# A change to a kernel

A Trainium2 kernel in raw Bass. Each change is traced through the code before it is run; then its result is given, and at the end why.

## The inputs

From the reference program:

~~~python
kernel_name = 'mk_gps_d2_gnn_r8_40cd40'
~~~

The reference program's inputs, by name, type and shape:

~~~text
x: float32 [1250, 512]
src: int32 [40000]
dst: int32 [40000]
edge_attr_8: float32 [40000, 8]
L0_gnn_Wq: float32 [512, 512]
L0_gnn_bq: float32 [512]
L0_gnn_Wk: float32 [512, 512]
L0_gnn_bk: float32 [512]
L0_gnn_Wv: float32 [512, 512]
L0_gnn_bv: float32 [512]
L0_gnn_Wo: float32 [512, 512]
L0_gnn_bo: float32 [512]
L0_gnn_ln_att_g: float32 [512]
L0_gnn_ln_att_b: float32 [512]
L0_gnn_ln_ff_g: float32 [512]
L0_gnn_ln_ff_b: float32 [512]
L0_gnn_W1: float32 [1024, 512]
L0_gnn_b1: float32 [1024]
L0_gnn_W2: float32 [512, 1024]
L0_gnn_b2: float32 [512]
L0_mix_Wq: float32 [512, 8, 64]
L0_mix_bq: float32 [8, 64]
L0_mix_Wk: float32 [512, 8, 64]
L0_mix_bk: float32 [8, 64]
L0_mix_Wv: float32 [512, 8, 64]
L0_mix_bv: float32 [8, 64]
L0_mix_Wo: float32 [8, 64, 512]
L0_mix_bo: float32 [512]
L0_mix_ln1_scale: float32 [512]
L0_mix_ln1_bias: float32 [512]
L0_mix_W1: float32 [512, 256]
L0_mix_b1: float32 [256]
L0_mix_W2: float32 [256, 512]
L0_mix_b2: float32 [512]
L0_mix_ln2_scale: float32 [512]
L0_mix_ln2_bias: float32 [512]
L0_ffn_ln_g: float32 [512]
L0_ffn_ln_b: float32 [512]
L0_ffn_Wq: float32 [512, 512]
L0_ffn_Wk: float32 [512, 512]
L0_ffn_Wv: float32 [512, 512]
L0_ffn_Wo: float32 [512, 512]
L0_ffn_qn_g: float32 [64]
L0_ffn_kn_g: float32 [64]
L0_ffn_gate_W: float32 [512, 8]
L0_ffn_gate_b: float32 [8]
L0_ffn_W1: float32 [8, 512, 256]
L0_ffn_b1: float32 [8, 256]
L0_ffn_W2: float32 [8, 256, 512]
L0_ffn_b2: float32 [8, 512]
L1_gnn_W_gcn: float32 [512, 512]
L1_gnn_b_gcn: float32 [512]
L1_gnn_W_dense: float32 [512, 512]
L1_gnn_b_dense: float32 [512]
L1_mix_w_qkv: float32 [1536, 512]
L1_mix_w_proj: float32 [512, 512]
L1_mix_b_proj: float32 [512]
L1_mix_w_q: float32 [8, 64]
L1_mix_w_k: float32 [8, 64]
L1_ffn_w_q: float32 [512, 512]
L1_ffn_keys: float32 [8, 256, 2, 32]
L1_ffn_weight_down_embed: float32 [8192, 512]
L1_ffn_weight_up_embed: float32 [8192, 512]
~~~

## The kernel

This version passes the check below. Parts that the changes do not touch are left out, as marked.

~~~python
from contextlib import ExitStack
import concourse.bass as bass
from concourse import mybir
ALU = mybir.AluOpType
ACT = mybir.ActivationFunctionType
AX_X = mybir.AxisListType.X
F32 = mybir.dt.float32
I32 = mybir.dt.int32
U32 = mybir.dt.uint32
BF16 = mybir.dt.bfloat16
F16 = mybir.dt.float16
KEY_HIGH = 2048.0
NODES = 1250
TP = 125
TILES = NODES // TP
C = 512
KC = C // 128
HEADS = 8
DH = C // HEADS
# ... lines 20 to 22 left out
EC = 320
# ... lines 24 to 33 left out
HID = 1024
# ... lines 35 to 46 left out
SLOT = 5120
def gps_two_layers(nc, d):
    ctx = ExitStack()
    with ctx:
# ... lines 51 to 53 left out
        arena = ctx.enter_context(nc.sbuf_tensor("arena", [128, TOP], F32))
        banks = ctx.enter_context(nc.psum_tensor("banks", [128, 8 * BANK], F32))
        class Space:
            def __init__(self, at, end):
                self.at, self.end = at, end
            def take(self, n):
                self.at += n
                assert self.at <= self.end, (self.at, self.end)
                return arena[:, self.at - n:self.at]
        def bank(b, n=1):
            return banks[:, b * BANK:(b + n) * BANK]
# ... lines 65 to 68 left out
        def chunks(flat, n=TP, k=KC):
            return flat[:, 0:k * n].rearrange("p (k n) -> p k n", k=k)
        def tok(t, n=1):
            return slice(t * TP, (t + n) * TP)
        X = rows(arena[:, 0:SLOT])
        XN = rows(arena[:, SLOT:2 * SLOT])
        slot = [arena[:, (2 + i) * SLOT:(3 + i) * SLOT] for i in range(4)]
        BIG = 6 * SLOT
        SMALL = 42480
        const = Space(SMALL, TOP)
# ... lines 79 to 97 left out
        z_rows, z_turned, z_cols = sem("z_ready"), sem("z_transposed"), sem("zT_ready")
        Z_FF, Z_FFN = TILES, 2 * TILES
# ... lines 100 to 151 left out
        def project(dst, xT, w, n=C, k=KC):
            for i in range(k):
                last = nc.tensor.matmul(dst, xT[:, i, :], w[:, i, 0:n], start=(i == 0), stop=(i == k - 1))
            return last
# ... lines 156 to 190 left out
        edge = Space(36864, SMALL)
# ... lines 192 to 203 left out
        early = Space(2 * SLOT, 3 * SLOT)
        bias = early.take(EC * HEADS)
# ... lines 206 to 210 left out
        rest = arena[:, 2 * SLOT:2 * SLOT + EC * ROW]
        FIRST_VALS = PART_TURNS * TC * ROW
        marks = Space(3 * SLOT, 4 * SLOT)
        parts3 = marks.take(EC * PART // 2).bitcast(BF16).rearrange("p (c n) -> p c n", n=PART)
        by_part = parts3[:, :, 0:3 * ROW].rearrange("p c (r w) -> p c r w", w=3)
        top_keys = Space(KEYS_AT, TOP)
# ... lines 217 to 264 left out
        def const_sp(sp):
# ... lines 266 to 268 left out
            sp.dma_start(bias[0:EP, 0:EC * HEADS], d["edge_attr_8"]).then_inc(s_bias, 16)
# ... lines 270 to 307 left out
        def spread_key(dst, c):
            b, k = divmod(c % EC, BLOCK_KEYS)
# ... lines 310 to 322 left out
        def copy_row(act, h):
            n, half = divmod(h, 2)
# ... lines 325 to 335 left out
        def edges_dve(dve):
# ... lines 337 to 362 left out
            by_head = bias[0:EP, 0:EC * HEADS].rearrange("p (c h) -> p h c", h=HEADS)
# ... lines 364 to 373 left out
            flat = bias[0:EP, 0:EC * HEADS].rearrange("p (c h) -> p c h", h=HEADS)
# ... lines 375 to 456 left out
        def edges_act(act):
# ... lines 458 to 462 left out
            act_link(act, nc.scalar.activation(by_edge[:, :, 0:HEADS],
                                               bias[0:EP, :].rearrange("p (c h) -> p c h", h=HEADS), ACT.Exp))
# ... lines 465 to 557 left out
        wm = Space(4 * SLOT, 6 * SLOT)
# ... lines 559 to 564 left out
        space = Space(BUF, KEYS_AT)
# ... lines 566 to 709 left out
        def mix_act(act):
            for t in range(TILES + 1):
# ... lines 712 to 722 left out
                if t >= 1:
                    act.wait_ge(m_tq, t)
                    nc.scalar.activation(qT_m[:, :, tok(t - 1)], chunks(bank(5)[:, :], TP), ACT.Copy).then_inc(m_qT, 1)
# ... lines 726 to 749 left out
            for t in range(TILES):
# ... lines 751 to 753 left out
                for m in range(2):
                    last = nc.scalar.activation(f1_m[t % 2][:, m, :], bank(2 + t % 2)[:, m * TP:(m + 1) * TP],
                                                ACT.Relu, bias=b1_m[:, m:m + 1])
# ... lines 757 to 765 left out
        def mix_pe(pe):
# ... lines 767 to 782 left out
            for t in range(TILES):
# ... lines 784 to 792 left out
                for j, w in enumerate((wq_m, wk_m, wv_m)):
# ... lines 794 to 796 left out
                    project(bank(2 + n % 2)[0:TP, :], xT_m[t % 2], w).then_inc(m_proj, 1)
# ... lines 798 to 813 left out
            def num_den(t):
                if t >= 2:
                    pe.wait_ge(m_att, t - 1)
                for j in range(PAIRS):
                    nc.tensor.matmul(bank(t % 2)[0:TP, j * 128:(j + 1) * 128], qT_m[:, j, tok(t)], kv_m[:, j, :],
# ... lines 819 to 821 left out
                for j in range(PAIRS):
                    last = nc.tensor.matmul(bank(2)[0:TP, 0:8], qT_m[:, j, tok(t)],
# ... lines 824 to 833 left out
            for t in range(TILES):
# ... lines 835 to 847 left out
                project(bank(5 + t % 2)[0:TP, :], xT_m[t % 2], wo_m).then_inc(m_wo, 1)
# ... lines 849 to 860 left out
            def hidden(t):
                pe.wait_ge(m_hT, t + 1)
                if t >= 2:
                    pe.wait_ge(m_r1, t - 1)
                for m in range(2):
                    for k in range(KC):
                        last = nc.tensor.matmul(bank(2 + t % 2)[:, m * TP:(m + 1) * TP],
                                                w1_m[:, k, m * 128:(m + 1) * 128], xT_m[t % 2][:, k, :],
                                                start=(k == 0), stop=(k == KC - 1))
                last.then_inc(m_f1, 1)
# ... lines 871 to 873 left out
            hidden(0)
            for t in range(TILES):
# ... lines 876 to 881 left out
                if t + 1 < TILES:
                    hidden(t + 1)
# ... lines 884 to 886 left out
                project(bank(5 + t % 2)[0:TP, :], f1_m[t % 2], w2_m, k=2).then_inc(m_f2, 1)
# ... lines 888 to 893 left out
        wg = Space(BIG, 36864)
        wq_g, wk_g, wv_g = (chunks(wg.take(KC * C), C) for _ in range(3))
        qT_g, kT_g, V_g = cols(slot[0]), cols(slot[3]), rows(slot[2])
        space = Space(BUF, TOP)
# ... lines 898 to 902 left out
        kept_g = Space(space.at, TOP)
# ... lines 904 to 931 left out
        def copy_shifts(act, b):
            act.wait_ge(g_shift, 3 * b + 2)
            first, n = SHIFT_TILES[b].start, len(SHIFT_TILES[b])
            for s in (0, 64):
                last = nc.scalar.activation(
                    shiftT[s:s + 8, tok(first, n)].rearrange("p (b n) -> p b n", n=TP),
# ... lines 938 to 945 left out
        fold = Space(BIG, 36864)
        dense_left, dense_right, wgd_out = (chunks(fold.take(KC * C), C) for _ in range(3))
        both_bias, bias_out, bg_col = bv_m, bk_m, bq_m[:, 0:KC]
        fold = Space(BUF + 4064, TOP)
        wq_col = fold.take(KC)
        wq_diag = fold.take(KC * HEADS).rearrange("p (k h) -> p k h", h=HEADS)
        fold = Space(TOP - 2 * KC * C - KC * KEYS, TOP)
# ... lines 953 to 1047 left out
        def gnn_act(act):
            act.wait_ge(s_bg, 16 * 2)
            def turned(t):
# ... lines 1051 to 1053 left out
                for k in range(KC):
                    last = nc.scalar.activation(zT_g[t % 2][:, k, :], bank(0)[:, k * TP:(k + 1) * TP],
                                                ACT.Identity, scale=lg_g[:, k:k + 1],
                                                bias=lg_g[:, KC + k:KC + k + 1])
                last.then_inc(z_cols, 1)
# ... lines 1059 to 1064 left out
            for t in range(TILES):
# ... lines 1066 to 1074 left out
                nc.scalar.activation(qT_g[:, :, tok(t)], chunks(bank(5)[:, :], TP), ACT.Copy, scale=DH ** -0.5)
                nc.scalar.activation(kT_g[:, :, tok(t)], chunks(bank(6)[:, :], TP), ACT.Copy).then_inc(g_qkT, 1)
# ... lines 1077 to 1083 left out
        def gnn_pe(pe):
            pe.wait_ge(s_wg, 16 * 3)
            def turn(t):
                pe.wait_ge(z_rows, t + 1)
                if t >= 1:
                    pe.wait_ge(z_cols, t)
                transpose_tile(chunks(bank(0)[:, :], TP), z_g[0:TP, :]).then_inc(z_turned, 1)
# ... lines 1091 to 1097 left out
            turn(0)
# ... lines 1099 to 1104 left out
            for t in range(TILES):
                pe.wait_ge(z_cols, t + 1)
                for j, w in enumerate((wq_g, wk_g, wv_g)):
                    if t >= 1:
                        pe.wait_ge(g_ev, 3 * t - 2 + j)
                    project(bank(2 + j)[0:TP, :], zT_g[t % 2], w).then_inc(g_proj, 1)
                    if j == 0:
                        if t >= 1:
                            sum_repeats(pe, gnn_turns[t - 1][-1])
                        if t + 1 < TILES:
                            turn(t + 1)
# ... lines 1116 to 1132 left out
            for u, (t, j, a, b) in enumerate(MAX_UNITS):
# ... lines 1134 to 1141 left out
                for e in range(2):
                    last = nc.tensor.matmul(unit_banks(u)[:, e, 0:b - a],
                                            qT_g[64 * e:64 * e + 64, j, tok(t)], kT_g[64 * e:64 * e + 64, j, a:b],
# ... lines 1145 to 1158 left out
        w2_g = chunks(slot[3], C, HID // 128)
        space = Space(3 * SLOT, 4 * SLOT)
        psum_g = [space.take(PAIRS * 2 * CHUNK).rearrange("p (j n) -> p j n", j=PAIRS) for _ in range(2)]
        w1_most, w1_last = arena[:, 30600:30600 + 3 * HID], space.take(HID)
        w1_g = [w1_most[:, k * HID:(k + 1) * HID] for k in range(3)] + [w1_last]
        space = Space(33792, SMALL)
# ... lines 1165 to 1173 left out
        space = Space(BUF, BUF + 4616)
# ... lines 1175 to 1200 left out
        def place(m):
            g, r = divmod(m, PER)
            n, h = divmod(r, 2)
            return g, n, h
        def chunk_and_tile(i):
            g, n = divmod(i, HALF)
            late, c = divmod(g, CHUNKS)
# ... lines 1208 to 1220 left out
        def att_sp(sp):
# ... lines 1222 to 1225 left out
            def load_block(i):
# ... lines 1227 to 1232 left out
                for v, w in BLOCK_PARTS:
                    spread(sp, edge_block(i)[0:TP, v:w, :], table[tok(b), c * CHUNK + v:c * CHUNK + w, :], s_tab[i % RING])
            for i in range(RING):
                load_block(i)
            for i in range(BLOCKS):
                c, b = chunk_and_tile(i)
                sp.wait_ge(a_cc, i + 1)
                spread(sp, adj_v[c][:, :, tok(b)], count_g[i % 2][0:TP, :, :], s_adj[i % 2])
# ... lines 1241 to 1248 left out
            sp.dma_start(w2_g.rearrange("p k n -> p (k n)"), d["L0_gnn_W2"]).then_inc(s_wf, 16)
# ... lines 1250 to 1257 left out
        def att_dve(dve):
            def inverse(g):
                dve.wait_ge(a_den, g + 1)
                late, c = divmod(g, CHUNKS)
# ... lines 1262 to 1337 left out
        def att_act(act):
            def copied(g):
                act.wait_ge(a_pv, PER * (g + 1))
                late, c = divmod(g, CHUNKS)
# ... lines 1342 to 1379 left out
        def att_pe(pe):
            pe.wait_ge(s_wo_g, 16)
            def scores(m):
# ... lines 1383 to 1389 left out
                if g < CHUNKS and n == 0 and h == 0:
                    pe.wait_ge(g_shift, 3 * (tok(2 * c + 1).start // TP // 4) + 3)
                for s in range(2):
                    for e in range(2):
                        nc.tensor.matmul(bank(at + e)[0:TP, CHUNK * s:CHUNK * (s + 1)],
                                         kT_g[64 * e:64 * e + 64, 2 * h + s, tok(b)],
# ... lines 1396 to 1413 left out
                        last = nc.tensor.matmul(
                            bank(h)[64 * e:64 * e + 64, CHUNK * s:CHUNK * (s + 1)],
                            V_g[0:TP, b, DH * head:DH * (head + 1)],
                            weights_of(m)[:, CHUNK * (2 * s + e):CHUNK * (2 * s + e + 1)],
                            start=(n == 0 and s == 0), stop=(n == HALF - 1 and s == 1), skip_group_check=True)
                last.then_inc(a_pv, 1)
            def counts(i):
                pe.wait_ge(a_ca, i + 1)
                if i >= 1:
                    pe.wait_ge(a_cc, i)
                for u in range(2):
                    last = nc.tensor.transpose(bank(2)[0:TP, u * TP:(u + 1) * TP],
                                               plain_g[i % 2][0:TP, u * TP:(u + 1) * TP], ident[0:TP, 0:TP])
                last.then_inc(a_ct, 1)
            def denominators(turn):
                pe.wait_ge(a_sum, ADDS * (turn + 1))
                if turn == 0:
                    pe.wait_ge(g_shift, 9)
                if 1 <= turn <= CHUNKS:
                    pe.wait_ge(a_r, turn)
                if turn > CHUNKS:
                    pe.wait_ge(a_x1, 2 * (turn - CHUNKS))
                for a in range(2):
                    for g in range(4):
                        j, e = divmod(4 * a + g, 2)
                        last = nc.tensor.matmul(bank(3)[32 * g:32 * g + 32, 0:CHUNK], eye32[0:TP, 32 * a:32 * a + 32],
                                                psum_g[turn % 2][0:TP, j, CHUNK * e:CHUNK * (e + 1)],
                                                start=(a == 0), stop=(a == 1), tile_position=(0, 32 * g), skip_group_check=True)
                last.then_inc(a_den, 1)
            def spread_inverses(c, half):
                if half == 0:
                    pe.wait_ge(a_r, CHUNKS + c + 1)
                else:
                    pe.wait_ge(a_at, 2 * c + 1)
                for v in range(2):
                    j = 2 * half + v
                    last = nc.tensor.matmul(bank(3)[:, CHUNK * v:CHUNK * (v + 1)], pick8[:, 128 * j:128 * (j + 1)],
                                            rden, start=True, stop=True)
                last.then_inc(a_bc, 1)
            def out(c, u):
                pe.wait_ge(a_at, 2 * c + 2)
                if u == 1:
                    pe.wait_ge(a_x1, 2 * c + 1)
                project(bank(3)[0:TP, :], qT_g[:, :, tok(2 * c + u)], wo_g).then_inc(a_wo, 1)
            scores(0)
            scores(1)
            turn_shifts(pe, 2)
            for n in range(3):
                nc.tensor.matmul(bank(2)[0:TP, :], ident[0:TP, 0:TP], V_g[0:TP, n, :], start=True, stop=True)
            for m in range(UNITS):
                g, n, h = place(m)
                r = m % PER
                if m + 2 < UNITS:
                    scores(m + 2)
                values(m)
                if h == 0:
                    counts(m // 2)
                if g > CHUNKS + 1 and r == OUT[1]:
                    out(g - CHUNKS - 2, 1)
                if g >= 1 and r == DEN:
                    denominators(g - 1)
                if g > CHUNKS:
                    for half in range(2):
                        if r == SPREAD[half]:
                            spread_inverses(g - CHUNKS - 1, half)
                    if r == OUT[0]:
                        out(g - CHUNKS - 1, 0)
            out(CHUNKS - 2, 1)
            unused_products(bank(4), wo_g[:, 0, :], 2)
            denominators(PASSES - 1)
            unused_products(bank(4), wo_g[:, 0, :], 2)
            for half in range(2):
                spread_inverses(CHUNKS - 1, half)
                unused_products(bank(4)[:, 0:C // 2], wo_g[:, 0, 0:C // 2], 1)
            for u in range(2):
                out(CHUNKS - 1, u)
                unused_products(bank(4)[:, 0:C // 2], wo_g[:, 0, 0:C // 2], 1)
            leave_stage(pe, "PE")
        space = Space(BUF, TOP)
        b2_g = space.take(C)
# ... lines 1494 to 1501 stand in the diff
        f_x = sem("ff_added")
        def ff_sp(sp):
            sp.wait_ge(s_stage, 9)
            for b, n in ((b2_g, "b2"), (b1_g, "b1"), (lf_g[:, 0:KC], "ln_ff_g"), (lf_g[:, KC:2 * KC], "ln_ff_b")):
                load(sp, b, "L0_gnn_" + n, s_wf)
        def ff_dve(dve):
            ln_stats_dve(dve, XN, 1e-5, gathered=True)
            dve.wait_ge(s_wf, 16 * 7)
            def z(t):
                if t >= 1:
                    dve.wait_ge(z_turned, Z_FF + t)
                normalize(z_f[0:TP, :], XN[0:TP, t, :], t).then_inc(z_rows, 1)
            z(0)
            z(1)
            z(2)
            for t in range(TILES):
                if t == 0:
                    dve.wait_ge(s_x, X_STORED + 32)
                if t == X_EARLY:
                    dve.wait_ge(s_x, X_STORED + 64)
                link(dve, nc.vector.tensor_tensor(X[0:TP, t, :], X[0:TP, t, :], XN[0:TP, t, :], ALU.add))
                link(dve, nc.vector.tensor_tensor(X[0:TP, t, :], X[0:TP, t, :], b2_g[0:TP, :], ALU.add))
                if t + 3 < TILES:
                    z(t + 3)
                dve.wait_ge(f_o, t + 1)
                nc.vector.tensor_tensor(X[0:TP, t, :], bank(6 + t % 2)[0:TP, :], X[0:TP, t, :],
                                        ALU.add).then_inc(f_x, 1)
                if t >= 1:
                    dve.wait_ge(f_x, t)
                    gather_stats(X, t - 1)
                if t == TILES - 3:
                    fold_dve(dve)
            dve.wait_ge(f_x, TILES)
            leave_stage(dve, "DVE")
        def ff_act(act):
# ... lines 1537 to 1565 stand in the diff
            def turn(t):
                pe.wait_ge(z_rows, Z_FF + t + 1)
# ... lines 1568 to 1598 stand in the diff
        qT_f, kT_f, V_f = cols(slot[0]), cols(slot[1]), rows(slot[2])
        Q_f, K_f = XN, rows(slot[3])
        space = Space(BUF, TOP)
        lg_f = wf.take(2 * KC)
        gain = wf.take(4)
        z_c = space.take(C)
        zT_c = [chunks(space.take(C)) for _ in range(2)]
        sq_c = [space.take(C) for _ in range(2)]
        ss, sr, sa, sv = (space.take(2 * TILES * HEADS) for _ in range(4))
        s_wc = sem("ffn_qkv_weights_loaded")
        c_proj = sem("ffn_projected")
        c_ev = sem("ffn_projection_read")
        c_sq = sem("ffn_squares_ready")
        c_ss = sem("ffn_squares_summed")
        c_sr = sem("ffn_norms_ready")
        c_n = sem("ffn_rows_normalized")
        c_tqk = sem("ffn_qk_transposed")
        c_qkT = sem("ffn_qkT_copied")
        def ffn_sp(sp):
            for w, n in ((wq_f, "Wq"), (wk_f, "Wk"), (wv_f, "Wv"), (wo_f, "Wo")):
                sp.dma_start(w.rearrange("p k n -> p (k n)"), d["L0_ffn_" + n]).then_inc(s_wc, 16)
            for b, n in ((lg_f[:, 0:KC], "ln_g"), (lg_f[:, KC:2 * KC], "ln_b"), (gain[:, 0:1], "qn_g"),
                         (gain[:, 1:2], "kn_g")):
                load(sp, b, "L0_ffn_" + n, s_wc)
        def fold_sp(sp):
            for w, n in ((left_w, "L1_mix_WqT"), (right_w, "L1_ffn_wqT"), (down_w, "L1_ffn_down")):
                sp.dma_start(w.rearrange("p k n -> p (k n)"), d[n]).then_inc(s_fw[1], 16)
            sp.dma_start(wq_col, d["L1_mix_w_q"]).then_inc(s_fw[1], 16)
            sp.wait_ge(f_step, 8)
            sp.dma_start(d["aq"], aq_out).then_inc(s_fold, 16)
            sp.dma_start(d["wqd"], wqd_out).then_inc(s_fold, 16)
        def fold_dve(dve):
            dve.wait_ge(s_fw[1], 16 * 4)
            link(dve, nc.vector.memset(wq_diag, 0.0))
            nc.vector.tensor_copy(wq_diag.rearrange("p k h -> p (k h)")[0:64, 0:KC * HEADS:10], wq_col[0:64, :])
            nc.vector.tensor_copy(wq_diag.rearrange("p k h -> p (k h)")[64:128, 1:KC * HEADS:10],
                                  wq_col[64:128, :]).then_inc(f_step, 1)
        def fold_part(dst, m, left, right):
            for k in range(KC):
                last = nc.tensor.matmul(dst, left[:, k, m * 128:(m + 1) * 128], right[:, k, :],
                                        start=(k == 0), stop=(k == KC - 1))
            return last
        def fold_dense_pe(pe, part):
            if part == 0:
                pe.wait_ge(s_fw[0], 16 * 4)
                for k in range(KC):
                    nc.tensor.matmul(bank(3)[0:1, :], bg_col[:, k:k + 1], dense_right[:, k, :], start=(k == 0), stop=False)
                last = nc.tensor.matmul(bank(3)[0:1, :], ones[0:2, 0:1], both_bias[0:2, :], start=False, stop=True)
            else:
                pe.wait_ge(f_step, part)
                last = fold_part(bank(3), part - 1, dense_left, dense_right)
            last.then_inc(f_part, 1)
        def fold_dense_act(act, part):
            act.wait_ge(f_part, part + 1)
            if part == 0:
                last = nc.scalar.activation(bias_out[0:1, :], bank(3)[0:1, :], ACT.Copy)
            else:
                last = nc.scalar.activation(wgd_out[:, part - 1, :], bank(3), ACT.Copy)
            last.then_inc(f_step, 1)
        def fold_query_pe(pe, between):
            pe.wait_ge(f_step, 6)
            for m in range(KC):
                fold_part(bank(5)[:, m * HEADS:(m + 1) * HEADS], m, left_w, wq_diag)
            for m in range(KC):
                if m == KC // 2:
                    between()
                for k in range(KC):
                    last = nc.tensor.matmul(bank(6 + m // 2)[:, KEYS * (m % 2):KEYS * (m % 2 + 1)],
                                            right_w[:, k, m * 128:(m + 1) * 128], down_w[:, k, :],
                                            start=(k == 0), stop=(k == KC - 1))
            last.then_inc(f_step, 1)
        def fold_query_act(act):
            act.wait_ge(f_step, 7)
            nc.scalar.activation(aq_out, bank(5)[:, 0:KC * HEADS], ACT.Copy)
            nc.scalar.activation(wqd_out, banks[:, 6 * BANK:8 * BANK], ACT.Copy,
                                 scale=1.0 / (1.0 + 1e-5) ** 0.5).then_inc(f_step, 1)
        def ffn_dve(dve):
            ln_stats_dve(dve, X, 1e-5, gathered=True)
            nc.vector.tensor_copy(root[0:TP, :], rstd[0:TP, :])
            link(dve, nc.vector.tensor_tensor(shift_n[0:TP, :], mv[0:TP, :, 1], rstd[0:TP, :], ALU.mult))
# ... lines 1679 to 1728 left out
        def ffn_act(act):
# ... lines 1730 to 1732 left out
            def zT(t):
                act.wait_ge(z_turned, Z_FFN + t + 1)
                if t >= 2:
                    act.wait_ge(c_proj, 3 * t - 3)
                for k in range(KC):
                    last = nc.scalar.activation(zT_c[t % 2][:, k, :], bank(t % 2)[:, k * TP:(k + 1) * TP],
                                                ACT.Identity, scale=lg_f[:, k:k + 1],
                                                bias=lg_f[:, KC + k:KC + k + 1])
                last.then_inc(z_cols, 1)
# ... lines 1742 to 1752 left out
            def turned(t):
                for which in range(2):
                    act.wait_ge(c_tqk, 2 * t + which + 1)
                    nc.scalar.activation((qT_f, kT_f)[which][:, :, tok(t)], chunks(qk_bank(t, which), TP), ACT.Copy,
                                         scale=gain[:, 2 * which:2 * which + 1]).then_inc(c_qkT, 1)
            zT(0)
            fold_query_act(act)
            for t in range(TILES):
# ... lines 1761 to 1764 left out
                if t + 1 < TILES:
                    zT(t + 1)
# ... lines 1767 to 1775 left out
        def ffn_pe(pe):
# ... lines 1777 to 1784 left out
            def turn(t):
                pe.wait_ge(z_rows, Z_FFN + t + 1)
                if t >= 2:
                    pe.wait_ge(z_cols, Z_FFN + t - 1)
                transpose_tile(chunks(bank(t % 2)[:, :], TP), z_c[0:TP, :]).then_inc(z_turned, 1)
            fold_query_pe(pe, lambda: turn(0))
            pe.wait_ge(s_wc, 16 * 8)
            for t in range(TILES):
                pe.wait_ge(z_cols, Z_FFN + t + 1)
                for j, w in enumerate((wq_f, wk_f, wv_f)):
                    if t >= 1:
                        pe.wait_ge(c_ev, 3 * t - 2 + j)
                    project(bank(2 + j)[0:TP, :], zT_c[t % 2], w).then_inc(c_proj, 1)
                    if j == 0 and t + 1 < TILES:
                        turn(t + 1)
# ... lines 1800 to 1806 left out
        space = Space(BUF, TOP)
        S_c = [[space.take(NODES) for _ in range(2)] for _ in range(2)]
        S_c.insert(1, [arena[:, 5 * SLOT + NODES * e:5 * SLOT + NODES * (e + 1)] for e in range(2)])
# ... lines 1810 to 1833 left out
        last_wf = Space(wf.at, SMALL)
# ... lines 1835 to 1839 left out
        gate_rows = [arena[0:EXPERTS, at:at + TP] for at in
                     [SLOT + EXPERTS * FF // 256 * C + 128 * t for t in range(8)] +
                     [5 * SLOT + EXPERTS * FF // 256 * C + C + 128 * t for t in range(2)]]
# ... lines 1843 to 1864 left out
        def gate_logits(pe, t):
# ... lines 1866 to 1868 left out
            for k in range(KC):
                last = nc.tensor.matmul(bank(7)[0:EXPERTS, 0:TP], gw_e[:, k, :], yT[:, k, tok(t)],
                                        start=(k == 0), stop=(k == KC - 1))
            last.then_inc(b_pe, 1)
        def causal_dve(dve):
# ... lines 1874 to 1909 left out
            for p in range(CSTEPS):
                t, j = divmod(p, PAIRS)
# ... lines 1912 to 1922 left out
        def causal_act(act):
            act.wait_ge(s_fold, 16 * 4)
            nc.scalar.activation(st_c[0:1, 63:64], ones[0:1, 0:1], ACT.Exp)
            def exp(p, e):
                t, j = divmod(p, PAIRS)
# ... lines 1928 to 1931 left out
                nc.scalar.activation(b, b, ACT.Exp, bias=nmx_c[p % 2][0:TP, e:e + 1],
# ... lines 1933 to 1949 left out
            def projected(t):
                act.wait_ge(b_pe, 4 * t + PROJECTED)
                nc.scalar.activation(yT[:, :, tok(t)], chunks(bank(7)[:, :], TP), ACT.Copy).then_inc(b_act, 1)
            for e in range(2):
                exp(0, e)
            for p in range(CSTEPS):
                t, j = divmod(p, PAIRS)
# ... lines 1957 to 1971 left out
        def causal_pe(pe):
            def scores(p, i):
                t, j = divmod(p, PAIRS)
# ... lines 1975 to 1978 left out
                for e in range(2):
                    last = nc.tensor.matmul(bank(2 * (n % 2) + e)[0:TP, 0:c1 - c0],
                                            qT_f[64 * e:64 * e + 64, j, tok(t)],
                                            kT_f[64 * e:64 * e + 64, j, c0:c1], start=True, stop=True)
                last.then_inc(b_s, 1)
            def turn(p, i):
                b0, b1 = block_parts[p // PAIRS][i]
                for e in range(2):
                    n = block_at(p) + 2 * i + e
                    pe.wait_ge(b_e, 2 * p + e + 1)
                    if n >= 2:
                        pe.wait_ge(b_pt, n - 1)
                    for b in range(b0, b1):
                        last = nc.tensor.transpose(bank(4 + e)[0:TP, 128 * (b - b0):128 * (b - b0) + TP],
                                                   S_c[p % 3][e][0:TP, b * TP:(b + 1) * TP], ident[0:TP, 0:TP])
                    last.then_inc(b_tp, 1)
            def values(p, i):
                t, j = divmod(p, PAIRS)
# ... lines 1997 to 2029 left out
            for p in range(CSTEPS):
                t, j = divmod(p, PAIRS)
# ... lines 2032 to 2034 left out
                for i in range(3):
                    if i < len(block_parts[t]):
                        turn(p, i)
# ... lines 2038 to 2058 left out
        w1_e = [arena[:, at:at + KC * 4 * FF].rearrange("p (k n) -> p k n", k=KC) for at in (BIG + KC * NODES, 2 * SLOT)]
        w2_e = [arena[:, at:at + NH // 2 * C].rearrange("p (k n) -> p k n", k=NH // 2) for at in (SLOT, 5 * SLOT)]
        space = Space(BUF, TOP)
        b2_e = arena[:, 5 * SLOT + NH // 2 * C:5 * SLOT + NH // 2 * C + C]
# ... lines 2063 to 2093 left out
        def expert_dve(dve):
# ... lines 2095 to 2111 left out
            for n in range(HIDDENS):
                p, e = divmod(n, EXPERTS)
# ... lines 2114 to 2136 left out
        def expert_act(act):
            def gelu(n):
# ... lines 2139 to 2142 left out
                for c in range(2):
                    last = nc.scalar.activation(hT_e[n % HIDDEN_RING][:, c, :], bank(2 + n % 3)[:, c * TWO:(c + 1) * TWO],
                                                ACT.Gelu_apprx_tanh, bias=b1_e[:, 2 * e + c:2 * e + c + 1])
# ... lines 2146 to 2163 left out
        def expert_hidden(pe, n):
            p, e = divmod(n, EXPERTS)
# ... lines 2166 to 2169 left out
            for c in range(2):
                at = (2 * e + c) % (NH // 2) * 128
                for k in range(KC):
                    last = nc.tensor.matmul(bank(2 + n % 3)[:, c * TWO:(c + 1) * TWO],
                                            w1_e[e // 4][:, k, at:at + 128], yT[:, k, tok(2 * p, 2)],
                                            start=(k == 0), stop=(k == KC - 1))
            last.then_inc(e_h, 1)
        def expert_pe(pe):
# ... lines 2178 to 2201 left out
            for n in range(HIDDENS):
                p, e = divmod(n, EXPERTS)
# ... lines 2204 to 2210 left out
                for u in range(2):
# ... lines 2212 to 2214 left out
                    if k >= 3:
                        before, u_before = divmod(k - 3, 2)
                        pe.wait_ge(e_x, expert_added(before // EXPERTS, before % EXPERTS, u_before))
                    for c in range(2):
                        last = nc.tensor.matmul(bank(5 + k % 3)[0:TP, :], hT_e[n % HIDDEN_RING][:, c, tok(u)],
# ... lines 2220 to 2223 left out
        STRIPS = 3 * 32 + HEADS
        mem = Space(3 * SLOT, 5 * SLOT)
# ... lines 2226 to 2228 left out
        scratch_n = Space(2 * SLOT + KC * NODES, 3 * SLOT)
# ... lines 2230 to 2232 left out
        space = Space(BUF, EXPERT_END)
# ... lines 2234 to 2245 left out
        late = Space(EXPERT_END, TOP)
# ... lines 2247 to 2264 left out
        mem = Space(SLOT, 2 * SLOT)
        S_p = [mem.take(HEADS * PAIR_CELLS) for _ in range(2)]
        U_p = mem.take(HEADS * (KEYS - LOW))
        R_p = arena[:, 3 * SLOT + KC * C:3 * SLOT + 2 * KC * C]
        mem = [Space(3 * SLOT + i * KC * C, 3 * SLOT + (i + 1) * KC * C) for i in (2, 3)]
        M_p = [m.take(HEADS * PAIR_CELLS) for m in mem]
        zr_p = [m.take(C) for m in mem]
        mem = Space(3 * SLOT + 4 * KC * C, 5 * SLOT)
        wqd_p, up_p = chunks(mem.take(KC * KEYS), KEYS), chunks(mem.take(2 * C), C, 2)
        mem = Space(BUF, BUF + KC * C)
# ... lines 2275 to 2280 left out
        mem = Space(chain_at, EXPERT_END)
        GT_p = [mem.take(2 * TP) for _ in range(4)]
        v0_p, i0_p = ([mem.take(HEADS * TOPK) for _ in range(2)] for _ in range(2))
        mem = Space(late_at, late_at + 2 * C)
# ... lines 2285 to 2341 left out
        def l1_sp(sp):
# ... lines 2343 to 2351 left out
            for b in range(TILES):
                spread(sp, adj[b], d["adj"][tok(b), :], s_an)
# ... lines 2354 to 2358 left out
            for t in range(TILES):
# ... lines 2360 to 2363 left out
                spread(sp, d["out"][tok(t), :], X[0:TP, t, :], s_out)
            sp.wait_ge(s_out, 32 * TILES)
        def l1_dve(dve):
# ... lines 2367 to 2394 left out
            for r in range(2):
# ... lines 2396 to 2416 left out
                if r == 0:
# ... lines 2418 to 2421 left out
                    for t in range(TILES):
                        last = nc.vector.tensor_tensor(adj[t][:, tok(t)], adj[t][:, tok(t)], ident[0:TP, 0:TP], ALU.add)
# ... lines 2424 to 2438 left out
        def l1_act(act):
# ... lines 2440 to 2443 left out
            for r in range(2):
# ... lines 2445 to 2448 left out
                nc.scalar.activation(wT_n[0:STRIPS, :], banks[0:STRIPS, 2 * BANK:2 * BANK + NODES], ACT.Exp,
                                     bias=st_n[0:STRIPS, 1:2], scale=DH ** -0.5,
# ... lines 2451 to 2463 left out
        def turned_row(act, n):
            act.wait_ge(n_tz, n + 1)
            t = n % TILES
            nc.scalar.activation(xnT[:, :, tok(t)], chunks(bank(n % 2), TP), ACT.Copy).then_inc(n_zT, 1)
# ... lines 2468 to 2472 left out
        def l1_pe(pe):
            pe.wait_ge(s_wn, 16 * 9)
            def h(t):
                if t >= 2:
                    pe.wait_ge(n_hs, t - 1)
                project(bank(t % 2)[0:TP, :], xnT[:, :, tok(t)], wgd_n).then_inc(n_hd, 1)
# ... lines 2479 to 2551 left out
        def neighbours(pe, n):
# ... lines 2553 to 2558 left out
            for t in range(TILES):
                nc.tensor.matmul(tile_bank(n), adj[t][:, tok(n)], H_n[0:TP, t, :], start=(t == 0), stop=False)
        def own(pe, n):
            for k in range(KC):
                last = nc.tensor.matmul(tile_bank(n), xnT[:, k, tok(n)], wM_n[:, k, :],
# ... lines 2564 to 2782 left out
        def last_act(act):
# ... lines 2784 to 2801 left out
            def mark_largest(t):
                act.wait_ge(p_ps, compared(t))
                nc.scalar.activation(largest_p[t % 2][0:TP, :], largest_p[t % 2][0:TP, :], ACT.Relu,
                                     bias=ones[0:TP, 0:1]).then_inc(p_e, 1)
# ... lines 2806 to 2815 left out
            def row(t):
# ... lines 2817 to 2819 left out
                nc.scalar.activation(zr_p[t % 2][0:TP, :], X[0:TP, t, :], ACT.Identity, scale=rstd[0:TP, t:t + 1],
                                     bias=shift_n[0:TP, t:t + 1]).then_inc(s_xn, 1)
# ... lines 2822 to 2831 left out
            for t in range(TILES):
# ... lines 2833 to 2839 left out
                for h in range(HEADS):
                    c = slice(PAIR_CELLS * h, PAIR_CELLS * (h + 1))
                    last = nc.scalar.activation(S[0:TP, c], S[0:TP, c], ACT.Exp, bias=nmax_p[t % 2][0:TP, h:h + 1])
# ... lines 2843 to 2848 left out
                for h in range(HEADS):
                    c = slice(PAIR_CELLS * h, PAIR_CELLS * (h + 1))
                    last = nc.scalar.activation(M[0:TP, c], M[0:TP, c], ACT.Relu, scale=marks[:, HEADS + h:HEADS + h + 1],
                                                bias=marks[:, h:h + 1])
# ... lines 2853 to 2863 left out
        def last_pe(pe):
# ... lines 2865 to 2909 left out
            def out(t):
                pe.wait_ge(p_gw, t + 1)
                project(bank(3)[0:TP, :], chunks(gwT_p, TP, 2), up_p, k=2).then_inc(p_o, 1)
# ... lines 2913 to 3073 left out
~~~

## The check

Each version is built for the chip and then run in the instruction-level simulator with its race detector on. The run must end, and the outputs must be finite and agree with the reference within bounds. A version can fail by a data race, a semaphore race, a deadlock, NaN or inf, wrong values, a read of memory that it has not written, or a refusal by the build. The simulator fills memory that was never written with NaN and refuses most reads of bytes that still belong to an earlier tile. The race detector takes semaphore waits and drains, with what follows from them, as order. Queue order serves between TensorE's matmuls and transposes, except in the row-tile case below; on another engine it does not order a compute instruction's write after an earlier compute instruction's read, whatever the distance. It also counts as data races, when nothing orders them, two engines on one PSUM bank and 32-partition quadrant, reads included; two matmuls from different row tiles of one tiling mode into one bank and quadrant; and two Pool instructions in which different Q7 cores both read or both write the same 16 partitions, the cores being counted from each operand's start partition. A wait on an engine's compute instruction covers its earlier compute instructions. Most reads of SBUF or PSUM bytes last written under another tensor's name are refused, padding included.

## Change 1, to the kernel above

~~~diff
--- before.py
+++ after.py
@@ -1494,8 +1494,8 @@
         lf_g = space.take(2 * KC)
         b1_g = space.take(8)
         z_f = space.take(C)
-        zT_f = [chunks(space.take(C)) for _ in range(2)]
-        hT_f = [chunks(space.take(8 * TP), TP, 8) for _ in range(2)]
+        zT_f = [chunks(space.take(KC * 2 * TP), 2 * TP) for _ in range(2)]
+        hT_f = [chunks(space.take(8 * 2 * TP), 2 * TP, 8) for _ in range(2)]
         f_h = sem("ff_hidden_ready")
         f_s = sem("ff_silu_ready")
         f_o = sem("ff_out_ready")
@@ -1537,29 +1537,30 @@
             ln_stats_act(act)
             act.wait_ge(s_wf, 16 * 7)
             def zT(t):
+                p, u = divmod(t, 2)
                 act.wait_ge(z_turned, Z_FF + t + 1)
-                if t >= 2:
-                    act.wait_ge(f_h, 2 * (t - 1))
+                if p >= 2:
+                    act.wait_ge(f_h, 4 * (p - 1))
                 for k in range(KC):
-                    last = nc.scalar.activation(zT_f[t % 2][:, k, :], bank(t % 2)[:, k * TP:(k + 1) * TP],
+                    last = nc.scalar.activation(zT_f[p % 2][:, k, tok(u)], bank(t % 2)[:, k * TP:(k + 1) * TP],
                                                 ACT.Identity, scale=lf_g[:, k:k + 1],
                                                 bias=lf_g[:, KC + k:KC + k + 1])
                 last.then_inc(z_cols, 1)
             zT(0)
             zT(1)
-            for t in range(TILES):
-                if t + 2 < TILES:
-                    zT(t + 2)
-                if t >= 2:
-                    act.wait_ge(f_o, t - 1)
-                for a in range(2):
-                    n = 2 * t + a
+            for p in range(TILES // 2):
+                if p >= 2:
+                    act.wait_ge(f_o, 2 * (p - 1))
+                for a in range(4):
+                    n = 4 * p + a
                     act.wait_ge(f_h, n + 1)
-                    for m in range(4):
-                        last = nc.scalar.activation(hT_f[t % 2][:, 4 * a + m, :],
-                                                    bank(2 + n % 4)[:, m * TP:(m + 1) * TP], ACT.Silu,
-                                                    bias=b1_g[:, 4 * a + m:4 * a + m + 1])
+                    for m in range(2):
+                        c = 2 * a + m
+                        last = nc.scalar.activation(hT_f[p % 2][:, c, :], bank(2 + a)[:, 2 * TP * m:2 * TP * (m + 1)],
+                                                    ACT.Silu, bias=b1_g[:, c:c + 1])
                     last.then_inc(f_s, 1)
+                    if a < 2 and p + 1 < TILES // 2:
+                        zT(2 * p + 2 + a)
             leave_stage(act, "ACT")
         def ff_pe(pe):
             pe.wait_ge(s_wf, 16 * 7)
@@ -1568,31 +1569,44 @@
                 if t >= 2:
                     pe.wait_ge(z_cols, Z_FF + t - 1)
                 transpose_tile(chunks(bank(t % 2)[:, :], TP), z_f[0:TP, :]).then_inc(z_turned, 1)
-            def hidden(t):
-                pe.wait_ge(z_cols, Z_FF + t + 1)
-                for a in range(2):
-                    n = 2 * t + a
-                    if n >= 4:
-                        pe.wait_ge(f_s, n - 3)
-                    for m in range(4):
-                        for k in range(KC):
-                            last = nc.tensor.matmul(bank(2 + n % 4)[:, m * TP:(m + 1) * TP],
-                                                    w1_g[k][:, (4 * a + m) * 128:(4 * a + m + 1) * 128],
-                                                    zT_f[t % 2][:, k, :], start=(k == 0), stop=(k == KC - 1))
-                    last.then_inc(f_h, 1)
+            def hidden(p, a):
+                n = 4 * p + a
+                if a == 0:
+                    pe.wait_ge(z_cols, Z_FF + 2 * p + 2)
+                if p >= 1:
+                    pe.wait_ge(f_s, n - 3)
+                for m in range(2):
+                    for k in range(KC):
+                        last = nc.tensor.matmul(bank(2 + a)[:, 2 * TP * m:2 * TP * (m + 1)],
+                                                w1_g[k][:, (2 * a + m) * 128:(2 * a + m + 1) * 128], zT_f[p % 2][:, k, :],
+                                                start=(k == 0), stop=(k == KC - 1))
+                last.then_inc(f_h, 1)
+            def ff_out(t):
+                p, u = divmod(t, 2)
+                pe.wait_ge(f_s, 4 * p + 4)
+                if t >= 2:
+                    pe.wait_ge(f_x, t - 1)
+                project(bank(6 + t % 2)[0:TP, :], hT_f[p % 2][:, :, tok(u)], w2_g, k=8).then_inc(f_o, 1)
             unused_products(bank(7), w2_g[:, 0, :], 6)
             turn(0)
             turn(1)
-            hidden(0)
-            for t in range(TILES):
-                if t + 2 < TILES:
-                    turn(t + 2)
-                if t + 1 < TILES:
-                    hidden(t + 1)
-                pe.wait_ge(f_s, 2 * t + 2)
-                if t >= 2:
-                    pe.wait_ge(f_x, t - 1)
-                project(bank(6 + t % 2)[0:TP, :], hT_f[t % 2], w2_g, k=8).then_inc(f_o, 1)
+            hidden(0, 0)
+            hidden(0, 1)
+            turn(2)
+            hidden(0, 2)
+            turn(3)
+            hidden(0, 3)
+            for p in range(TILES // 2):
+                more = p + 1 < TILES // 2
+                if more:
+                    for a in range(4):
+                        hidden(p + 1, a)
+                ff_out(2 * p)
+                if p + 2 < TILES // 2:
+                    turn(2 * p + 4)
+                ff_out(2 * p + 1)
+                if p + 2 < TILES // 2:
+                    turn(2 * p + 5)
             leave_stage(pe, "PE")
         wf = Space(5 * SLOT + 2 * KC * HID, SMALL)
         wq_f, wk_f, wv_f, wo_f = (chunks(wf.take(KC * C), C) for _ in range(4))
~~~

### Trace

1. Hunks in order.
 - Allocation: each `zT_f` grows from `take(C)` to `take(KC * 2 * TP)`, and each `hT_f` from 8*TP to 8*2*TP words, in `Space(BUF, TOP)`.
 - `ff_act`: `zT` writes half `tok(u)` of `zT_f[p % 2]`. The SiLU loop goes over five pairs and reads banks 2 to 5. Waits on `f_h` and `f_o` are rescaled, and `zT` calls move inside the loop.
 - `ff_pe`: `hidden(p, a)` makes 250-column products into bank 2+a. `ff_out(t)` uses banks 6 and 7. The order of turns changes.

2. Shapes. `chunks(space.take(1000), 250)` gives [128, 4, 250] and `chunks(space.take(2000), 250, 8)` gives [128, 8, 250]. A hidden group fills 0:250 and 250:500 of one bank, inside 512 fp32. The bank's second group starts after its first has closed, so `first_mm` clearing bits does no harm. w1 block 2a+m runs 0 to 7 and matches `b1_g[:, c]`. `hT_f[p % 2][:, :, tok(u)]` gives [128, 8, 125] for eight k steps. Shapes and partitions are legal.

3. Pacing of the first trips.
 - PE: turn(0), turn(1), hidden(0,0) at z_cols +2, hidden(0,1), turn(2) at z_cols +1, hidden(0,2), turn(3) at z_cols +2, hidden(0,3).
 - DVE: z(3) is issued at t=0 before `f_o`, and it waits for z_turned +3, which turn(2) gives. turn(3) therefore has its row.
 - ACT: SiLU(0,0) at f_h 1, zT(2) at turned +3, SiLU(0,1), zT(3) at turned +4, then a=2 and a=3.
 Could a circular wait form? hidden(1,0) needs z_cols +4, given by zT(3), which depends only on turn(3). It needs f_s 1, already given. No cycle.

4. Middle and last trips.
 - After ff_out(0), turn(4) needs z(4). DVE issues that at t=1, after f_o 1. z(4) needs z_turned +4, which is met. turn(5) follows ff_out(1), and z(5) at t=2 needs f_o 2 and turned +5, both available.
 - ACT at p=1: SiLU n=4, zT(4) with f_h 4, SiLU n=5, zT(5). hidden(2,0) needs z_cols +6.
 - The last turns are 8 and 9, at p=2. At p=3 hidden(4,*) runs, then ff_out(6) and ff_out(7). At p=4 only ff_out(8) and ff_out(9) remain, with f_s 20.
 Counts end at f_h 20, f_s 20, f_o 10 and f_x 10, so deadlock is closed.

5. Buffer reuse.
 - `zT_f[0]` for p=2 is written after f_h 4, when all hidden(0,*) are complete. `hT_f[0]` for p=2 is written after f_o 2, when both readers are complete.
 - Bank 2+a: hidden(p,a) waits f_s 4p+a-3, exactly the SiLU of the same bank one pair before.
 - Banks 0 and 1: turn(t) waits z_cols +(t-1), so zT(t-2) has read that bank.
 - Banks 6 and 7: ff_out(t) waits f_x t-1, so tile t-2 has been added.
 These reuses all have their wait.

6. Placement in the arena. Old layout from BUF: `b2_g` 512, `lf_g` 8, `b1_g` 8, `z_f` 512, two `zT_f` of 512 and two `hT_f` of 1000. The sum is 4064 words. The new one is 1040 + 2000 + 4000 = 7040 words. The value 4064 occurs in an unchanged line: `fold = Space(BUF + 4064, TOP)`, then `wq_col = fold.take(KC)` and `wq_diag = fold.take(KC * HEADS)`. So `wq_col` is at BUF+4064 to 4068 and `wq_diag` at BUF+4068 to 4100. New `hT_f[0]` spans BUF+3040 to 5040. Offset 1024 within it is chunk c=4, column 24. Thus `wq_col` is columns 24 to 27 of chunk 4 and `wq_diag` columns 28 to 59, on the same 128 partitions. Chunk 4 is written by SiLU a=2, m=0, and columns 0 to 124 belong to the even tile.

7. Are the lifetimes apart? `ff_dve` calls `fold_dve(dve)` at `t == TILES - 3`, t=7. It executes `nc.vector.memset(wq_diag, 0.0)` and two copies from `wq_col`, after `f_o` 8 and `f_x` 7. The last pair, p=4, uses `hT_f[0]` again: ACT writes chunk 4 after f_o 6 and f_h 19, and PE reads it in ff_out(8), after f_s 20 and f_x 7.

8. Does a wait order these? ACT's write at p=4, a=2 waits on PE's hidden(4,2), with nothing from DVE's fold. DVE's f_o 8 comes from ff_out(7), which PE issues after hidden(4,3). That hidden waits only f_s 16, the end of pair 3. Hence f_o 8 proves SiLU n=15, not n=18. The `f_x` 7 that ff_out(8) waits for is incremented before the fold. DVE's memset is therefore unordered both with ACT's SiLU write and with PE's read of `hT_f[0]`. These are different engines, so queue order gives nothing. The Trainium skill's architecture page says engines run in parallel and synchronize only through semaphores.

9. The DMA of `wq_col` in `fold_sp`. Its call site is not printed. Landing before the first SiLU, it is overwritten by activations; landing during the stage, it can also overwrite them; with no wait between, it races with them either way. In both cases the DVE copies read words that ACT writes at p=4 without order. The finding of step 8 does not depend on that call site.

10. Other fold regions. `Space(TOP - 2 * KC * C - KC * KEYS, TOP)` might also meet the larger layout, but BUF and TOP are in lines left out, so its distance cannot be formed. The space check against TOP cannot be totalled either. `BUF + 4616` bounds a different stage.

11. Weighing: pairing, PSUM use and waits are consistent, while `hT_f[0]` has grown over the fold's `wq_col` and `wq_diag`. Wrong values in the last pair or in the folded query weights are possible, but unordered accesses to the same SBUF words exist on every schedule. The race detector is expected to report first, between DVE's fold at t=7 and the last pair's ACT write or PE read, or earlier at the `wq_col` DMA.

Verdict before the run: it fails with a data race (chance of passing: 4 in 100).

### Result

The version failed with a data race.

~~~text
RaceCondition: Single-core race (core 0)
WRITE(arena) without proper synchronization with prior op WRITE(arena) that updates fold_weights_loaded_1 to 64, but this WRITE only waited on fold_weights_loaded_1 >= 0. The prior op is SDMA packets on HWDGE queue of SP (qSPDynamicHW) engines 0,1,2,3,4,5,6,7,8,9,10,11,12,13,14,15 (#491 on engine 0).
Prior Instruction I-742 :  SP DMACopy out=[dt.float32@arena_set+47104:[[53200, 128], [1, 4]]] in=[dt.float32@L1_mix_w_q_set:[[4, 128], [1, 4]]] queue=qSPDynamicHW mode=Copy oob_is_err=True cce_op=AluOpType.bypass single_packet=False ant_dge_precooked=True  update:S[fold_weights_loaded_1]+=16
Current Instruction I-3665 : ACT Activation wait:S[ff_hidden_ready]>=3 out=[dt.float32@arena_set+47080:[[53200, 128], [1, 250]]] in=[dt.float32@banks_set+2048:[[4096, 128], [1, 250]], dt.float32@arena_set+43564:[[53200, 128], [1, 1]], 1, 0] func=ActivationFunctionType.Silu 
~~~

## Trying a fix

Steps 6 and 9 found this: 47104 is `wq_col`, and 47080 with 250 columns is chunk 4 of `hT_f[0]`. These give BUF 43040, so `hT_f[1]` starts at 48080, likely on `right_w` (step 10). Both `hT_f` buffers need space outside the fold's, ordered against earlier and later users.

~~~diff
--- before.py
+++ after.py
@@ -1496,5 +1496,5 @@
         z_f = space.take(C)
         zT_f = [chunks(space.take(KC * 2 * TP), 2 * TP) for _ in range(2)]
-        hT_f = [chunks(space.take(8 * 2 * TP), 2 * TP, 8) for _ in range(2)]
+        hT_f = [chunks(slot[1][:, 16 * TP * i:16 * TP * (i + 1)], 2 * TP, 8) for i in range(2)]
         f_h = sem("ff_hidden_ready")
         f_s = sem("ff_silu_ready")
~~~

The feed-forward space now ends at BUF+3040, below 4064. The two `hT_f` take the first 4000 words of `slot[1]`, where `psum_g` lay, and stop at `w1_last`. PE's last `denominators` precedes `hidden(0, 0)`, whose `f_h` the first SiLU awaits; `kT_f` is written only after later PE transposes. The pair counts of steps 3 to 5 hold. The main risk is a left-out line that uses `slot[1]` during this stage. Chance of passing: 88 in 100.

The patched version passed the check.

The run reported nothing unordered or unwritten once both `hT_f` lie in `slot[1]`; it did not test the two moves apart, and the patched version was not run on a chip. The patch cures the fault: the buffers leave the fold's words, with no wait added and the pairing kept whole. That `right_w` lies at 48080 was a guess at left-out lines. No further place needs mending in the printed lines.

## Why change 1 failed

The deciding rule is the message's: a write over a DMA's destination must be ordered after its completion. Before the change no wait was needed: the old buffers took 512+8+8+512+1024+2000 = 4064 words and ended exactly where `fold` begins.

A chip would be harmed (not run). If the DMA lands before a SiLU, activations replace `wq_col`, and `fold_dve` copies them into `wq_diag`. Its memset and copies also touch `hT_f[0]` while the last pair may use it. The DMA page of the Trainium skill makes the full completion count the sign that data has landed.

The trace in hindsight. The forecast was right. Step 6 decided it, by setting 7040 words against `BUF + 4064`. The reported pair is the one of step 9, the DMA into `wq_col`, met already at p=0. Steps 7 and 8 found a second race on the same overlap, with `fold_dve` at t=7; the run stopped before it, and the patched version lacks it because the buffers moved. Step 10 left the other fold space open. The message's row length of 53200 gives TOP, so that space starts at 49104 − 4·KEYS, below the end of `hT_f[1]` at 50080: it overlapped too. Steps 9 and 10 rested on left-out lines. The patched version keeps the pairing and waits of steps 3 to 5.

To carry over. When a buffer in a hand-placed arena grows, compare its new end with every fixed offset that other regions start from, such as `BUF + 4064`, and check whether a prefetch or another stage's work lives there during the buffer's use.
